# A change to a kernel

A Trainium2 kernel in Tile for eight cores. Each change is traced through the code before it is run; then its result is given, and at the end why.

## The inputs

From the reference program:

~~~python
kernel_name = 'mk_flamingo_gated_d1_seqx_r4_378b94'
~~~

The reference program's inputs, by name, type and shape, before any split over the cores:

~~~text
x: bfloat16 [16, 256, 256]
ctx_1024: bfloat16 [16, 256, 256]
g_xattn: bfloat16 [1]
g_ffn: bfloat16 [1]
L0_xattn_gamma_media: bfloat16 [256]
L0_xattn_beta_media: bfloat16 [256]
L0_xattn_gamma_lat: bfloat16 [256]
L0_xattn_beta_lat: bfloat16 [256]
L0_xattn_Wq: bfloat16 [256, 1024]
L0_xattn_bq: bfloat16 [1024]
L0_xattn_Wkv: bfloat16 [256, 2048]
L0_xattn_bkv: bfloat16 [2048]
L0_xattn_Wo: bfloat16 [1024, 256]
L0_xattn_bo: bfloat16 [256]
L0_ffn_Wg: bfloat16 [256, 8]
L0_ffn_bg: bfloat16 [8]
L0_ffn_W1: bfloat16 [8, 256, 1024]
L0_ffn_b1: bfloat16 [8, 1024]
L0_ffn_W2: bfloat16 [8, 1024, 256]
L0_ffn_b2: bfloat16 [8, 256]
~~~

## The kernel

This version passes the check below. Parts that the changes do not touch are left out, as marked.

~~~python
import ml_dtypes
import numpy as np
from concourse import bass, mybir
from concourse.libnrt import PhysicalAddress, get_dma_mask_from_physical, logical_to_physical_core_id
AF = mybir.ActivationFunctionType
OP = mybir.AluOpType
AX = mybir.AxisListType
BF = mybir.dt.bfloat16
F32 = mybir.dt.float32
F16 = mybir.dt.float16
I32 = mybir.dt.int32
EN = mybir.EngineType
EPS = 1e-5
RMAX = 1e18
H, DH, D, INNER, E, F = 8, 128, 256, 1024, 8, 1024
def input_shard_spec():
    s = (("core_a", "core_b", "hbm"), None, None)
    return {"x": s, "ctx_1024": s}
def kernel(tc, ins, outs):
    nc = tc.nc
    ins = {k: v[(slice(None),) * len(v.shape)] for k, v in ins.items()}
    out = outs[0][:, :, :]
    consts_np = np.concatenate([np.eye(128), np.tile(np.arange(8), (128, 1))], axis=1).astype(np.float32)
    bits_np = np.concatenate([np.eye(128), np.triu(np.ones((128, 128)), 1)], axis=1).astype(ml_dtypes.bfloat16)
    bits_d = nc.inline_tensor(bits_np, name="bits_c")
    consts_d = nc.inline_tensor(consts_np, name="consts_c")
    iota1_d = nc.inline_tensor(np.tile(np.arange(1, 513, dtype=np.float16), (128, 1)), name="iota1_c")
    with (
        tc.sbuf_pool(name="const", bufs=1) as cp,
        tc.sbuf_pool(name="work", bufs=2) as wp,
        tc.psum_pool(name="ps", bufs=3) as ps,
        tc.manual_schedule(),
    ):
        Kern(tc, nc, ins, out, cp, wp, ps, consts_d, iota1_d, bits_d).run()
class Kern:
    def __init__(self, tc, nc, ins, out, cp, wp, ps, consts_d, iota1_d, bits_d):
        self.tc, self.nc, self.ins, self.out = tc, nc, ins, out
        self.cp, self.wp, self.ps = cp, wp, ps
        self.consts_d, self.iota1_d, self.bits_d = consts_d, iota1_d, bits_d
        self.only = None
        self.side = []
    def big(self):
        return self.ps.tile([128, 2, 256], F32, name="st", tag="st")
    def od(self):
        return self.ps.tile([128, 512], F32, name="od", tag="od", bufs=2)
    def mm(self, shape, dt=F32):
        if self.only is not None:
            v = self.only[:, 0:int(np.prod(shape[1:]))]
            return v.rearrange("p (a c) -> p a c", a=shape[1]) if len(shape) == 3 else v
        return self.ps.tile(shape, dt, name="mm", tag="mm")
    def load(self):
        nc, cp, ins = self.nc, self.cp, self.ins
        sp, pool = nc.sync, nc.gpsimd
        self.xt = [cp.tile([128, 2, D], BF, name=f"xt{b}") for b in range(2)]
        self.ct = [cp.tile([128, 2, D], BF, name=f"ct{b}") for b in range(2)]
        self.zeros = cp.tile([128, 256], BF, name="zeros")
        nc.vector.memset(self.zeros[:], 0.0)
        xv = ins["x"].rearrange("b (n p) d -> b p n d", p=128)
        cv = ins["ctx_1024"].rearrange("b (n p) d -> b p n d", p=128)
        nc.scalar.preload_act_table_set("natural_log_exp_and_others")
        sp.dma_start(out=self.xt[0][:], in_=xv[0])
        sp.dma_start(out=self.ct[0][:], in_=cv[0])
        bits = cp.tile([128, 256], BF, name="bits")
        sp.dma_start(out=bits[:], in_=self.bits_d[:])
        self.identb, self.trib = bits[:, 0:128], bits[:, 128:256]
        rowsA = cp.tile([128, 128], BF, name="rowsA")
        rowsB = cp.tile([128, 128], BF, name="rowsB")
# ... lines 68 to 70 left out
        r0 = 0
        for nm, n, eng in (("L0_xattn_gamma_media", 2, sp), ("L0_xattn_beta_media", 2, pool), ("L0_xattn_gamma_lat", 2, sp),
                           ("L0_xattn_beta_lat", 2, pool), ("L0_xattn_bq", 8, pool)):
            eng.dma_start(out=rowsA[r0:r0 + n, :], in_=ins[nm].rearrange("(n p) -> n p", p=128))
            self.R[nm] = (0, r0)
            r0 += n
        r0 = 0
        for nm, n in (("L0_ffn_b1", 64), ("L0_ffn_b2", 16), ("L0_xattn_bkv", 16)):
            src = ins[nm]
            src = src.flatten() if len(src.shape) > 1 else src
            pool.dma_start(out=rowsB[r0:r0 + n, :], in_=src.rearrange("(n p) -> n p", p=128))
            self.R[nm] = (1, r0)
            r0 += n
        self.rows = (rowsA, rowsB)
        self.wkv = cp.tile([128, 2, 2 * INNER], BF, name="wkv")
        wkv = ins["L0_xattn_Wkv"].rearrange("(k p) n -> p k n", p=128)
        self.wq = cp.tile([128, 2, INNER], BF, name="wq")
        wq = ins["L0_xattn_Wq"].rearrange("(k p) n -> p k n", p=128)
        sp.dma_start(out=self.wkv[:, :, 0:INNER], in_=wkv[:, :, 0:INNER])
        sp.dma_start(out=self.wq[:], in_=wq)
        sp.dma_start(out=self.wkv[:, :, INNER:2 * INNER], in_=wkv[:, :, INNER:2 * INNER])
        sp.dma_start(out=self.xt[1][:], in_=xv[1])
        sp.dma_start(out=self.ct[1][:], in_=cv[1])
        consts = cp.tile([128, 136], F32, name="consts")
        sp.dma_start(out=consts[:], in_=self.consts_d[:])
        self.ident, self.iota8 = consts[:, 0:128], consts[:, 128:136]
        self.wo = cp.tile([128, 8, D], BF, name="wo")
        sp.dma_start(out=self.wo[:], in_=ins["L0_xattn_Wo"].rearrange("(k p) n -> p k n", p=128))
        ga = cp.tile([128, 2], BF, name="ga")
        for i, nm in enumerate(("g_xattn", "g_ffn")):
            sp.dma_start(out=ga[:, i:i + 1], in_=ins[nm].rearrange("(o n) -> o n", o=1).broadcast_to([128, 1]))
        self.bob = cp.tile([128, D], BF, name="bob")
        sp.dma_start(out=self.bob[:], in_=ins["L0_xattn_bo"].rearrange("(o n) -> o n", o=1).broadcast_to([128, D]))
        bg = cp.tile([128, E], BF, name="bg")
        sp.dma_start(out=bg[:], in_=ins["L0_ffn_bg"].rearrange("(o n) -> o n", o=1).broadcast_to([128, E]))
        wg = cp.tile([128, 2, E], BF, name="wg")
        sp.dma_start(out=wg[:], in_=ins["L0_ffn_Wg"].rearrange("(k p) n -> p k n", p=128))
        self.iota1 = cp.tile([128, 512], F16, name="iota1")
        sp.dma_start(out=self.iota1[:], in_=self.iota1_d[:])
        self.w1 = [cp.tile([128, 2, F], BF, name=f"w1_{e}") for e in range(E)]
        self.w2 = [cp.tile([128, 8, D], BF, name=f"w2_{e}") for e in range(E)]
        self.onesb = cp.tile([128, 128], BF, name="onesb")
        pool.memset(self.onesb[:], 1.0)
        self.wgf = cp.tile([128, 2, E], F32, name="wgf")
        pool.tensor_scalar(self.wgf[:], wg[:], 1.0 / (1.0 + 1e-6), None, OP.mult)
        self.wg = wg
        self.mx = [cp.tile([128, 2, 8], F32, name=f"mx{b}") for b in range(2)]
        self.OH = [cp.tile([128, 2, 2, E], F32, name=f"OH{b}") for b in range(2)]
        self.base = [cp.tile([128, E], F32, name=f"base{b}") for b in range(2)]
        self.bgf = cp.tile([128, E], F32, name="bgf")
        pool.tensor_scalar(self.bgf[:], bg[:], 1.0 / (1.0 + 1e-6), None, OP.mult)
        self.ga = ga
        self.tg = cp.tile([128, 2], F32, name="tg")
        self.cols = [cp.tile([128, 128], F32, name=f"cols{t}") for t in range(2)]
        self.kvT = cp.tile([128, 2, 1024], BF, name="kvT")
        self.vv = cp.tile([128, 8, INNER], BF, name="vv", tag="share")
        self.oT = cp.tile([128, H, 512], BF, name="oT")
        self.xr = cp.tile([128, 4, D], F32, name="xr")
        self.x2 = cp.tile([128, 4, D], F32, name="x2")
        self.yT = [cp.tile([128, 2, 768], BF, name=f"yT{b}") for b in range(2)]
        self.ye = [cp.tile([128, 2, 256], BF, name=f"ye{b}") for b in range(2)]
        self.xnb = [cp.tile([128, 2, D], BF, name=f"xnb{b}") for b in range(2)]
        self.pos1 = [cp.tile([128, 2, E], F32, name=f"pos1_{b}") for b in range(2)]
        self.ci = [cp.tile([128, 16], I32, name=f"ci{b}") for b in range(2)]
        self.bad = [cp.tile([128, 1], I32, name=f"bad{b}") for b in range(2)]
        self.rc = [cp.tile([128, 16], F32, name=f"rc{b}") for b in range(2)]
        self.pw = [[cp.tile([128, 2, 2], F32, name=f"{nm}{b}") for nm in ("w12", "s12")] for b in range(2)]
        self.passes = [(b, e) for b in range(2) for e in range(E)]
        self.parts, self.Ps, self.num = {}, {}, {}
        self.regs, self.sr, self.P_, self.xs, self.hT = {}, {}, {}, {}, {}
        self.q, self.k, self.S_, self.PT_, self.O_, self.T_ = {}, {}, {}, {}, {}, {}
    def load_expert(self, i):
        e = i // 2
        w, src = (self.w2[e], "L0_ffn_W2") if i % 2 else (self.w1[e], "L0_ffn_W1")
        self.nc.sync.dma_start(out=w[:], in_=self.ins[src][e].rearrange("(k p) n -> p k n", p=128))
    def col(self, nm, i, n=1):
        t, r0 = self.R[nm]
        return self.cols[t][:, r0 + i:r0 + i + n]
    def front_rest(self):
        yield from self.ln_steps(1)
        yield from self.bo_fold()
        yield from self.center_gate()
    def gap(self, n):
        for _ in range(n):
            yield
    def spawn(self, g):
        if self.only is None:
            self.side.append(g)
        else:
            for _ in g:
                pass
    def tick(self, n=1):
        for _ in range(n):
            while self.side:
                g = self.side.pop(0)
                try:
                    next(g)
                    self.side.append(g)
                    break
                except StopIteration:
                    pass
    def drain(self):
        while self.side:
            self.tick()
    def warm(self, n):
        p = self.big()
        for _ in range(n):
            self.nc.tensor.matmul(p[:, 0, :], self.zeros[:, 0:128], self.zeros[:], start=True, stop=True)
    def make_cols(self, t):
        nc = self.nc
        pc = self.mm([128, 128], BF)
        nc.tensor.transpose(pc[:], self.rows[t][:], self.identb[:])
        nc.vector.tensor_copy(self.cols[t][:], pc[:])
    def make_tg(self):
        nc, tg = self.nc, self.tg
        nc.scalar.activation(tg[:], self.ga[:], AF.Exp, scale=2.0)
        nc.vector.tensor_scalar(tg[:], tg[:], 1.0, None, OP.add)
        nc.vector.reciprocal(tg[:], tg[:])
        nc.vector.tensor_scalar(tg[:], tg[:], -2.0, 1.0, OP.mult, OP.add)
    def bo_fold(self):
        nc = self.nc
        bvb = self.wp.tile([128, 8, 128], BF, name="bvb", tag="ys")
        nc.gpsimd.tensor_copy(bvb[:], self.col("L0_xattn_bkv", 8, 8)[:, :, None].broadcast_to([128, 8, 128]))
        yield
        p = self.mm([128, D])
        for h in range(H):
            nc.tensor.matmul(p[:], bvb[:, h, :], self.wo[:, h, :], start=h == 0, stop=h == 7)
        t = self.wp.tile([128, D], F32, name="tbo", tag="r", bufs=6)
        nc.vector.tensor_tensor(t[:], p[:], self.bob[:], OP.add)
        yield
        nc.vector.tensor_scalar(t[:], t[:], self.tg[:, 0:1], None, OP.mult)
        yield
        for n in range(4):
            nc.gpsimd.tensor_tensor(self.xr[:, n, :], t[:], self.xt[n // 2][:, n % 2, :], OP.add)
            yield
    def center_gate(self):
        nc = self.nc
        p = self.mm([128, E])
        for k in range(2):
            nc.tensor.matmul(p[:], self.onesb[:], self.wg[:, k, :], start=k == 0, stop=k == 1)
        nc.vector.scalar_tensor_tensor(self.wgf[:], p[:, None, :].broadcast_to([128, 2, E]), -1.0 / D / (1.0 + 1e-6), self.wgf[:],
                                       OP.mult, OP.add)
        yield
    def ln_steps(self, b):
        nc, wp = self.nc, self.wp
        srcs = [(self.xt[b], 0), (self.xt[b], 1), (self.ct[b], 0), (self.ct[b], 1)]
        mv = wp.tile([128, 4, 2], F32, name="mv4")
        for i, (t, n) in enumerate(srcs):
            st = wp.tile([128, 6], F32, name="st6", bufs=4)
# ... lines 220 to 223 left out
        rs = wp.tile([128, 4], F32, name="rs4")
# ... lines 225 to 231 left out
        xh = wp.tile([128, 4, D], BF, name="xh", tag="xn", bufs=1)
# ... lines 233 to 236 left out
        pt = self.mm([128, 2, 2, 256], BF)
        for w, nm in enumerate(("lat", "media")):
# ... lines 239 to 241 left out
        for w, nm in enumerate(("lat", "media")):
# ... lines 243 to 247 left out
    def ln_first(self):
        nc, wp = self.nc, self.wp
        srcs = [(self.xt[0], 0), (self.xt[0], 1), (self.ct[0], 0), (self.ct[0], 1)]
        mv = wp.tile([128, 4, 2], F32, name="mv4")
        sts = [wp.tile([128, 6], F32, name="st6", bufs=4) for _ in srcs]
        def stats(i):
            t, n = srcs[i]
            nc.vector.bn_stats(sts[i][:], t[:, n, :])
        def aggr(i):
            nc.vector.bn_aggr(mv[:, i, :], sts[i][:])
# ... lines 258 to 264 left out
        rs = wp.tile([128, 4], F32, name="rs4")
# ... lines 266 to 273 left out
        xh = wp.tile([128, 4, D], BF, name="xh", tag="xn", bufs=1)
        evac = []
        for w, nm in enumerate(("lat", "media")):
            pt = [self.mm([128, 256], BF), self.ps.tile([128, 256], BF, name="st", tag="st")]
# ... lines 278 to 305 left out
    def kproj(self, u):
        nc = self.nc
        b, h = divmod(u, 8)
        k_ = self.wp.tile([128, 512], BF, name="k", bufs=4)
        p = self.mm([128, 512])
        for k in range(2):
            nc.tensor.matmul(p[:], self.wkv[:, k, h * 128:(h + 1) * 128], self.kvT[:, k, b * 512:(b + 1) * 512],
                             start=k == 0, stop=k == 1)
        nc.vector.tensor_copy(k_[:], p[:])
        self.k[u] = k_
        self.tick(2)
    def qproj(self, u):
        nc = self.nc
        b, h = divmod(u, 8)
        q = self.wp.tile([128, 256], BF, name="q", bufs=4)
        p = self.mm([128, 512])
        for k in range(2):
            nc.tensor.matmul(p[:, 0:256], self.wq[:, k, h * 128:(h + 1) * 128], self.kvT[:, k, b * 512 + 256:(b + 1) * 512],
                             start=k == 0, stop=k == 1)
        nc.scalar.activation(q[:], p[:, 0:256], AF.Identity, bias=self.col("L0_xattn_bq", h))
        self.q[u] = q
    def score(self, u, hf):
        nc = self.nc
        q, k_ = self.q[u], self.k[u]
        if hf == 0:
            self.PT_[u] = self.wp.tile([128, 4, 256], BF, name="PT", bufs=4)
        PT = self.PT_[u]
        s = self.big()
        for j in range(2):
            jt = 2 * hf + j
            nc.tensor.matmul(s[:, j, :], k_[:, jt * 128:(jt + 1) * 128], q[:], start=True, stop=True)
        nc.scalar.activation(PT[:, 2 * hf:2 * hf + 2, :], s[:], AF.Exp, scale=DH ** -0.5)
    def add1(self, u):
        t1 = self.wp.tile([128, 2, 256], BF, name="t1", bufs=2)
        PT = self.PT_[u]
        (self.nc.gpsimd if u < 14 else self.nc.vector).tensor_tensor(t1[:], PT[:, 0:2, :], PT[:, 2:4, :], OP.add)
        self.T_[u] = t1
    def add2(self, u):
        t1 = self.T_.pop(u)
        t2 = self.wp.tile([128, 256], BF, name="t2", bufs=2)
        self.nc.vector.tensor_tensor(t2[:], t1[:, 0, :], t1[:, 1, :], OP.add)
        self.S_[u] = t2
        self.tick(2)
    def av(self, u):
        nc = self.nc
        b, h = divmod(u, 8)
        PT, t2 = self.PT_.pop(u), self.S_.pop(u)
        o = self.od()
        nc.tensor.matmul(o[:, 256:512], self.onesb[:], t2[:], start=True, stop=True)
        for j in range(4):
            nc.tensor.matmul(o[:, 0:256], self.vv[:, 4 * b + j, h * 128:(h + 1) * 128], PT[:, j, :], start=j == 0, stop=j == 3)
        r = self.wp.tile([128, 256], F32, name="r", tag="r", bufs=6)
        nc.scalar.activation(r[:], o[:, 256:512], AF.Ln)
        self.O_[u] = (o, r)
        self.tick(2 if u > 7 else 1)
    def rexp(self, u):
        b, h = divmod(u, 8)
        r = self.O_[u][1]
        self.nc.scalar.activation(r[:], r[:], AF.Exp, scale=-1.0)
        self.nc.sync.dma_start(out=self.rc[b][16 * h:16 * h + 16, :], in_=r[0:1, :])
    def norm(self, u):
        b, h = divmod(u, 8)
        o, r = self.O_.pop(u)
        self.nc.vector.tensor_tensor(self.oT[:, h, b * 256:(b + 1) * 256], o[:, 0:256], r[:], OP.mult)
        self.tick(2)
    def project_out(self, n):
        nc = self.nc
        p = self.mm([128, D])
        for h in range(H):
            nc.tensor.matmul(p[:], self.oT[:, h, n * 128:(n + 1) * 128], self.wo[:, h, :], start=h == 0, stop=h == 7)
        nc.vector.scalar_tensor_tensor(self.x2[:, n, :], p[:], self.tg[:, 0:1], self.xr[:, n, :], OP.mult, OP.add)
    def project_part(self, hs):
        for n in (2, 3):
            if n not in self.parts:
                self.parts[n] = self.mm([128, 512])
            p = self.parts[n]
            for h in hs:
                self.nc.tensor.matmul(p[:, 0:D], self.oT[:, h, n * 128:(n + 1) * 128], self.wo[:, h, :], start=h == 0, stop=False)
    def project_rest(self, n):
        nc, p, h = self.nc, self.parts.pop(n), H - 1
        nc.tensor.matmul(p[:, 0:D], self.oT[:, h, n * 128:(n + 1) * 128], self.wo[:, h, :], start=False, stop=True)
        nc.vector.scalar_tensor_tensor(self.x2[:, n, :], p[:, 0:D], self.tg[:, 0:1], self.xr[:, n, :], OP.mult, OP.add)
    def newton(self, rs, v):
        nc, wp = self.nc, self.wp
        nc.vector.tensor_scalar(rs[:].bitcast(I32), v[:].bitcast(I32), -0.5, float(0x5F376908), OP.mult, OP.add)
        yield
        nt = wp.tile([128, 2], F32, name="nt2")
        for c in (1.5008789, 1.5000006):
            nc.vector.scalar_tensor_tensor(nt[:], rs[:], -0.5, rs[:], OP.mult, OP.mult)
            yield
            nc.vector.tensor_tensor(nt[:], nt[:], v[:], OP.mult)
            yield
            nc.vector.scalar_tensor_tensor(rs[:], nt[:], c, rs[:], OP.add, OP.mult)
            yield
    def route(self, b):
        nc, wp = self.nc, self.wp
        x2 = self.x2
        mv = wp.tile([128, 2, 2], F32, name="mv2")
        t = self.mm([128, 2, 256])
        for i in range(2):
            st = wp.tile([128, 6], F32, name="st6", bufs=4)
# ... lines 407 to 412 left out
        xT = wp.tile([128, 2, 256], F32, name="xT", bufs=1)
        nc.scalar.copy(xT[:], t[:])
        v = wp.tile([128, 2], F32, name="ve2")
        nc.vector.tensor_scalar(v[:], mv[:, :, 1], EPS, None, OP.add)
        yield
        rs = wp.tile([128, 2], F32, name="rs2")
        g = self.mm([128, 2, E])
        dots = [(i, k) for i in range(2) for k in range(2)]
        def dot():
            i, k = dots.pop(0)
            nc.tensor.matmul(g[:, i, :], xT[:, k, i * 128:(i + 1) * 128], self.wgf[:, k, :], start=k == 0, stop=k == 1)
        if b == 0:
# ... lines 425 to 427 left out
            yield from self.gap(2)
            while dots:
                dot()
        else:
            yield from self.newton(rs, v)
            yield from self.gap(2)
            while dots:
                dot()
                yield
        gs = wp.tile([128, 2, E], F32, name="gs")
        for i in range(2):
            nc.vector.scalar_tensor_tensor(gs[:, i, :], g[:, i, :], rs[:, i:i + 1], self.bgf[:], OP.mult, OP.add)
            yield
        mx, OH, base = self.mx[b], self.OH[b], self.base[b]
        ix = wp.tile([128, 2, 8], mybir.dt.uint32, name="ix")
        for i in range(2):
# ... lines 444 to 448 left out
        ixf = wp.tile([128, 2, 2], F32, name="ixf")
        nc.vector.tensor_copy(ixf[:], ix[:, :, 0:2])
        yield
        nc.vector.tensor_tensor(OH[:], self.iota8[:, None, None, :].broadcast_to([128, 2, 2, E]),
                                ixf[:, :, :, None].broadcast_to([128, 2, 2, E]), OP.is_equal)
        yield
        M = wp.tile([128, 2, E], BF, name="M")
        nc.vector.tensor_tensor(M[:], OH[:, :, 0, :], OH[:, :, 1, :], OP.add)
        yield
        for i in range(2):
            nc.vector.tensor_scalar(self.xnb[b][:, i, :], x2[:, 2 * b + i, :], mv[:, i, 0:1], rs[:, i:i + 1], OP.subtract, OP.mult)
            yield
        yield from self.gap(12 if b else 2)
        C = self.mm([128, 3, E])
        for i in range(2):
            nc.tensor.matmul(C[:, 2, :], self.onesb[:], M[:, i, :], start=i == 0, stop=i == 1)
        nc.tensor.matmul(C[:, 0, :], self.trib[:], M[:, 0, :], start=True, stop=True)
        nc.tensor.matmul(C[:, 1, :], self.onesb[:], M[:, 0, :], start=True, stop=False)
        nc.tensor.matmul(C[:, 1, :], self.trib[:], M[:, 1, :], start=False, stop=True)
        ci = self.ci[b]
        N = wp.tile([128, E], F32, name="N")
        nc.vector.tensor_copy(N[:], C[:, 2, :])
        yield
        nc.vector.tensor_scalar(ci[:, 0:E], C[:, 2, :], 1.0, None, OP.max)
        yield
        inc = wp.tile([128, E], F32, name="inc")
        nc.vector.tensor_tensor_scan(inc[:], self.onesb[:, 0:E], N[:], 0.0, OP.mult, OP.add)
        yield
        nc.vector.scalar_tensor_tensor(self.pos1[b][:], C[:, 0:2, :], 1.0, M[:], OP.add, OP.mult)
        yield
        nc.vector.tensor_tensor(ci[:, 8:16], inc[:], N[:], OP.subtract)
        yield
        nc.vector.tensor_tensor(base[:], inc[:], N[:], OP.subtract)
        if b == 0:
            self.spawn(self.pairs(0))
        yield
    def pairs(self, b):
        nc, wp = self.nc, self.wp
        mx, OH, base = self.mx[b], self.OH[b], self.base[b]
        dw = wp.tile([128, 2], F32, name="dw")
        nc.vector.tensor_tensor(dw[:], mx[:, :, 0], mx[:, :, 1], OP.subtract)
        yield
        w12 = self.pw[b][0]
        nc.scalar.activation(dw[:], dw[:], AF.Tanh if b else AF.Exp, scale=0.5 if b else -1.0)
        sl = wp.tile([128, 2, E], F32, name="sl")
        nc.vector.tensor_tensor(sl[:], self.pos1[b][:], base[:, None, :].broadcast_to([128, 2, E]), OP.add)
        yield
        if b:
            nc.vector.tensor_scalar(w12[:, :, 0], dw[:], 0.5, 0.5, OP.mult, OP.add)
        else:
            nc.vector.tensor_scalar(dw[:], dw[:], 1.0, None, OP.add)
            yield
            nc.vector.reciprocal(w12[:, :, 0], dw[:])
        yield
        so = wp.tile([128, 2, 2, E], F32, name="so")
        nc.vector.tensor_tensor(so[:], OH[:], sl[:, :, None, :].broadcast_to([128, 2, 2, E]), OP.mult)
        yield
        nc.vector.tensor_scalar(w12[:, :, 1], w12[:, :, 0], -1.0, 1.0, OP.mult, OP.add)
        yield
        nc.vector.tensor_reduce(self.pw[b][1][:], so[:], AX.X, OP.add)
        yield
        nc.vector.tensor_scalar(w12[:], w12[:], self.tg[:, 1:2], None, OP.mult)
        yield
    def check_denominators(self, b):
        nc, wp = self.nc, self.wp
        good = wp.tile([128, 2, 16], F32, name="good")
# ... lines 515 to 517 left out
        yield
        nc.vector.tensor_tensor(good[:, 0, :], good[:, 0, :], good[:, 1, :], OP.mult)
        yield
        gsum = wp.tile([128, 1], F32, name="gsum")
        nc.vector.tensor_reduce(gsum[:], good[:, 0, :], AX.X, OP.add)
        yield
        gb = wp.tile([128, 1], BF, name="gb")
        nc.vector.tensor_copy(gb[:], gsum[:])
        yield
        yield from self.gap(10)
        p = self.mm([128, 1])
        nc.tensor.matmul(p[:], self.onesb[:], gb[:], start=True, stop=True)
        nc.vector.tensor_scalar(self.bad[b][:], p[:], 2047.5, None, OP.is_lt)
        yield
    def make_Pw(self, b, i, eng):
        for _ in self.Pw_steps(b, i, eng):
            pass
    def Pw_steps(self, b, i, eng):
        if i == 0:
            self.Ps[b] = self.wp.tile([128, 2, 512], BF, name="Ps")
        w12, s12 = self.pw[b]
        Pw = self.wp.tile([128, 2, 512], BF, name="Pw", bufs=2)
        for c in range(2):
            eng.tensor_scalar(Pw[:, c, :], self.iota1[:], s12[:, i, c:c + 1], w12[:, i, c:c + 1], OP.is_equal, OP.mult)
            yield
        eng.tensor_tensor(self.Ps[b][:, i, :], Pw[:, 0, :], Pw[:, 1, :], OP.add)
    def load_vals(self, b):
        return self.nc.values_load_multi_w_load_instructions(
            self.ci[b][0:1, 0:E], engines=[EN.PE, EN.Activation, EN.DVE], min_val=1, max_val=256,
            skip_runtime_bounds_check_because="counts over 256 tokens, clamped to at least 1")[1]
    def load_bases(self, b):
        return self.nc.values_load_multi_w_load_instructions(
            self.ci[b][0:1, E:2 * E], engines=[EN.DVE], min_val=0, max_val=512,
            skip_runtime_bounds_check_because="exclusive sums of counts that add up to 512")[1]
    def load_regs(self, b):
        return [self.load_vals(b), self.load_bases(b)]
    def moves(self, j):
        nc = self.nc
        b, e = self.passes[j]
        n = self.regs[b][0][e]
        par = 2 * (j % 4)
        r = {}
        for nm, eng in (("pe", nc.tensor), ("a", nc.scalar), ("v", nc.vector)):
            if nm not in self.num:
                self.num[nm] = {v: eng.to_reg(v) for v in ((0, 1) if nm == "pe" else (1, 2, 256))}
            k = self.num[nm]
            shapes = ([(k[1], n)], [(k[0], n)] if nm == "pe" else [(k[1], n), (k[256], k[2])])
            r[nm], r[nm + "2"] = eng.shape_register(par), eng.shape_register(par + 1)
            eng.move_shape([r[nm], r[nm + "2"]], list(shapes))
        return r
    def safe_softmax(self, b):
        nc, wp = self.nc, self.wp
        scale = DH ** -0.5
        self.only = self.ps.tile([128, 512], F32, name="mm", tag="mm")
        pt = self.ps.tile([128, 4, 256], BF, name="st", tag="st")
        o = self.od()
        q = wp.tile([128, 256], BF, name="q", bufs=4)
        k_ = wp.tile([128, 512], BF, name="k", bufs=4)
        P = wp.tile([128, 2, 256], BF, name="Pf", tag="t1")
        PT = wp.tile([128, 4, 256], BF, name="PT", bufs=4)
        nm = wp.tile([128, 1], F32, name="nm", bufs=1)
        sm = wp.tile([128, 1], F32, name="sm", bufs=1)
        t, r0 = self.R["L0_xattn_bq"]
        with self.tc.For_i(0, H) as h:
            hs = bass.ds(h * 128, 128)
            s = self.mm([128, 512])
            for k in range(2):
                nc.tensor.matmul(s, self.wkv[:, k, hs], self.kvT[:, k, b * 512:(b + 1) * 512], start=k == 0, stop=k == 1)
            nc.vector.tensor_copy(k_[:], s)
            for k in range(2):
                nc.tensor.matmul(s[:, 0:256], self.wq[:, k, hs], self.kvT[:, k, b * 512 + 256:(b + 1) * 512], start=k == 0, stop=k == 1)
            nc.vector.tensor_scalar(q[:], s[:, 0:256], self.cols[t][:, bass.ds(h + r0, 1)], None, OP.add)
            for it in range(2):
                nc.tensor.matmul(s, q[:, it * 128:(it + 1) * 128], k_[:], start=True, stop=True)
                nc.vector.tensor_reduce(nm[:], s, AX.X, OP.max, negate=True)
                nc.vector.tensor_scalar(nm[:], nm[:], scale, None, OP.mult)
                nc.scalar.activation(P[:], s.rearrange("p (a c) -> p a c", a=2), AF.Exp, bias=nm[:], scale=scale, accum_out=sm[:])
                nc.vector.reciprocal(sm[:], sm[:])
                nc.vector.tensor_scalar(P[:], P[:], sm[:], None, OP.mult)
                for j in range(4):
                    nc.tensor.transpose(pt[:, j, it * 128:(it + 1) * 128], P[:, j // 2, (j % 2) * 128:(j % 2 + 1) * 128], self.identb[:])
            nc.vector.tensor_copy(PT[:], pt[:])
            for j in range(4):
                nc.tensor.matmul(o[:, 0:256], self.vv[:, 4 * b + j, hs], PT[:, j, :], start=j == 0, stop=j == 3)
# ... lines 602 to 604 left out
        for _ in self.route(b):
            pass
        nc.scalar.preload_act_table_set("silu_and_others")
        self.only = None
    def guard(self, b):
        nc = self.nc
        _, (bad,) = nc.values_load_multi_w_load_instructions(
            self.bad[b][0:1, 0:1], min_val=0, max_val=1, skip_runtime_bounds_check_because="a comparison's result")
        with self.tc.If(bad != 0, preferred_fallthrough_block=True):
            self.safe_softmax(b)
    def onehot(self, j):
        nc, wp = self.nc, self.wp
        b, e = self.passes[j]
        r = self.sr[j] = self.moves(j)
        P = self.P_[j] = wp.tile([128, 2, 256], BF, name="Pm", bufs=3)
        for i in range(2):
            nc.vector.tensor_scalar(P[:, i, :].shape_from_register(r["v"]), self.iota1[:, 0:256].shape_from_register(r["v"]),
                                    self.pos1[b][:, i, e:e + 1], None, OP.is_equal)
            self.tick()
    def gather(self, j):
        nc, wp = self.nc, self.wp
        b, e = self.passes[j]
        r, P = self.sr[j], self.P_.pop(j)
        xg = self.mm([128, 2, 256])
        for k in range(2):
            for i in range(2):
                nc.tensor.matmul(xg[:, k, :].shape_from_register(r["pe"]), self.xnb[b][:, i, k * 128:(k + 1) * 128],
                                 P[:, i, :].shape_from_register(r["pe"]), start=i == 0, stop=i == 1)
        xs = self.xs[j] = wp.tile([128, 2, 256], BF, name="xs", bufs=2)
        if b == 0 and e:
            nc.scalar.activation(xs[:].shape_from_register(r["a2"]), xg[:].shape_from_register(r["a2"]), AF.Identity)
        else:
            nc.vector.tensor_copy(xs[:].shape_from_register(r["v2"]), xg[:].shape_from_register(r["v2"]))
        self.tick()
    def up(self, j):
        nc, wp = self.nc, self.wp
        b, e = self.passes[j]
        r, xs = self.sr[j], self.xs.pop(j)
        hT = self.hT[j] = wp.tile([128, 8, 256], BF, name="hT", bufs=2)
        t, r0 = self.R["L0_ffn_b1"]
        for g in range(4):
            p = self.big()
            fold = g == 3 or (b == 0 and g == 1)
            for q in range(2):
                m = 2 * g + q
                o = p[:, q, :]
                if fold:
                    row = r0 + e * 8 + m
                    nc.tensor.matmul(o.shape_from_register(r["pe"]), self.rows[t][:],
                                     self.identb[:, row:row + 1].broadcast_to([128, 256]).shape_from_register(r["pe2"]), start=True, stop=False)
                for k in range(2):
                    nc.tensor.matmul(o.shape_from_register(r["pe"]), self.w1[e][:, k, m * 128:(m + 1) * 128],
                                     xs[:, k, :].shape_from_register(r["pe"]), start=k == 0 and not fold, stop=k == 1)
            if fold:
                nc.scalar.activation(hT[:, 2 * g:2 * g + 2, :].shape_from_register(r["a2"]), p[:].shape_from_register(r["a2"]), AF.Silu)
            else:
                for q in range(2):
                    m = 2 * g + q
                    nc.scalar.activation(hT[:, m, :].shape_from_register(r["a"]), p[:, q, :].shape_from_register(r["a"]), AF.Silu,
                                         bias=self.col("L0_ffn_b1", e * 8 + m))
            yield
    def down(self, j):
        nc = self.nc
        b, e = self.passes[j]
        r, hT = self.sr[j], self.hT.pop(j)
        ye = self.ye[j % 2]
        t, r0 = self.R["L0_ffn_b2"]
        o = self.od()[:].rearrange("p (d n) -> p d n", d=2)
        for dm in range(2):
            y = o[:, dm, :]
            row = r0 + e * 2 + dm
            nc.tensor.matmul(y.shape_from_register(r["pe"]), self.rows[t][:],
                             self.identb[:, row:row + 1].broadcast_to([128, 256]).shape_from_register(r["pe2"]), start=True, stop=False)
            for m in range(8):
                nc.tensor.matmul(y.shape_from_register(r["pe"]), self.w2[e][:, m, dm * 128:(dm + 1) * 128],
                                 hT[:, m, :].shape_from_register(r["pe"]), start=False, stop=m == 7)
                if m == 3 or (m == 7 and dm == 0):
                    yield
        if b == 0 and e < 6:
            nc.scalar.activation(ye[:].shape_from_register(r["a2"]), o.shape_from_register(r["a2"]), AF.Identity)
        else:
            nc.vector.tensor_copy(ye[:].shape_from_register(r["v2"]), o.shape_from_register(r["v2"]))
        self.tick()
        nc.vector.tensor_copy(self.yT[b][:, :, bass.ds(self.regs[b][1][e], 256)], ye[:])
        self.tick()
        yield
    def ffn_pass(self, j, prev=True, ahead=True, hooks={}, late=False):
        up = self.up(j)
        dn = self.down(j - 1) if prev else iter(())
        for g in range(4):
            if late and g == 0:
                self.onehot(j + 1)
            next(up)
            next(dn, None)
            if g == (2 if late else 1) and ahead:
                self.gather(j + 1)
            if g == 2 and ahead and j + 2 < len(self.passes) and not (j + 2 == E):
                self.onehot(j + 2)
            self.tick(2)
            if g in hooks:
                hooks[g]()
        for _ in up:
            pass
        for _ in dn:
            pass
    def ptrans(self, Ps):
        nc, wp = self.nc, self.wp
        pt = self.mm([128, 4, 256], BF)
        for c in range(4):
            for i in range(2):
                nc.tensor.transpose(pt[:, c, i * 128:(i + 1) * 128], Ps[:, i, c * 128:(c + 1) * 128], self.identb[:])
        PsT = wp.tile([128, 4, 256], BF, name="PsT")
        nc.vector.tensor_copy(PsT[:], pt[:])
        return PsT
    def combine(self, b, PsT):
        nc, wp = self.nc, self.wp
        yT = self.yT[b]
        ys = wp.tile([128, 4, 256], BF, name="ys", tag="ys")
        for q in range(2):
            pt = self.mm([128, 2, 256], BF)
            for c in range(2):
                for k in range(2):
                    nc.tensor.transpose(pt[:, c, k * 128:(k + 1) * 128], yT[:, k, (2 * q + c) * 128:(2 * q + c + 1) * 128], self.identb[:])
            (nc.scalar.copy if b and q else nc.vector.tensor_copy)(ys[:, 2 * q:2 * q + 2, :], pt[:])
        mine = self.cp.tile([128, 2, D], BF, name=f"mine{b}")
        yield
        for i in range(2):
            p = self.mm([128, 512])
            for c in range(4):
                nc.tensor.matmul(p[:, 0:D], PsT[:, c, i * 128:(i + 1) * 128], ys[:, c, :], start=c == 0, stop=c == 3)
            nc.vector.tensor_tensor(mine[:, i, :], p[:, 0:D], self.x2[:, 2 * b + i, :], OP.add)
        self.send(b, mine)
        yield
    def send(self, b, mine):
        tc, nc = self.tc, self.nc
        parts = [slice(0, 1), slice(1, 2)] if b else [slice(0, 2)]
        ev = [self.every[:, b, :, q, :] for q in parts]
        with tc.collective(replica_groups=[list(range(8))], shared_outs=ev, sems=len(parts), alternate_barrier_sems=True) as cc:
            for arm in tc.SwitchCoreId([EN.Pool], n=128):
                rank = arm.logical % 8
                first = arm.logical - rank
                root = PhysicalAddress.from_phys(logical_to_physical_core_id(first, 0))
                if rank:
                    mask = get_dma_mask_from_physical(arm.pa.phys, root.phys)
                    for e, q, sem in zip(ev, parts, cc.sems):
                        cc.remote_dma(e[:, rank], mine[:, q, :], remote_sem=sem, pid=root.pnc, routing_id=root.rid, dma_engine_mask=mask)
                else:
                    cc.wait_entry_barrier(synchronizes=ev)
                    total = sum(get_dma_mask_from_physical(logical_to_physical_core_id(first + r, 0), root.phys).bit_count() for r in range(1, 8))
                    for e, sem in zip(ev, cc.sems):
                        cc.wait_inc(sem, total, acquire=[e])
        ov = self.out.rearrange("(r c) (n p) d -> c p r n d", c=2, p=128)
        nc.sync.dma_start(out=ov[b][:, 0], in_=mine[:])
        for n in range(2):
            nc.sync.dma_start(out=ov[b][:, 1:8, n, :], in_=self.every[:, b, 1:8, n, :])
    def run(self):
        nc = self.nc
        self.load()
        for b in range(2):
            nc.gpsimd.memset(self.yT[b][:].rearrange("p k n -> p (k n)").bitcast(mybir.dt.uint32), 0)
            nc.gpsimd.memset(self.ye[b][:].rearrange("p k n -> p (k n)").bitcast(mybir.dt.uint32), 0)
        def step(*gens):
            for g in gens:
                next(g, None)
        self.ln_first()
        vq = [(0, jt, c) for c in range(2) for jt in range(4)] + [(1, jt, c) for c in range(2) for jt in range(4)]
        for u in range(-3, 16):
# ... lines 772 to 787 left out
            if u + 3 < 16:
                self.qproj(u + 3)
            for _ in range(0 if u == -3 else 2 if u < 0 else 1):
                if vq:
                    self.proj_v(*vq.pop(0))
            if u >= 14:
                self.drain()
                self.project_part(range(5) if u == 14 else (5,))
            if u >= 0:
                self.av(u)
# ... lines 798 to 801 left out
            if u == 4:
                pass
            if u == 8:
                self.drain()
# ... lines 806 to 813 left out
        nc.scalar.preload_act_table_set("silu_and_others")
        PsT = {}
        self.guard(0)
        self.warm(6)
        self.regs[0] = [self.load_vals(0), None]
        self.onehot(0)
        self.norm(15)
        self.onehot(1)
        self.gather(0)
        for n in (2, 3):
            self.project_rest(n)
        self.regs[0][1] = self.load_bases(0)
        self.make_Pw(0, 0, nc.gpsimd)
        self.make_Pw(0, 1, nc.gpsimd)
        def tr(b):
            PsT[b] = self.ptrans(self.Ps[b])
        for j in range(2 * E):
            hooks = {}
            if j == 0:
                hooks[0] = lambda: self.side.append(self.route(1))
            if j == 3:
                self.side.append(self.check_denominators(1))
            if j == E - 2:
                self.drain()
                self.guard(1)
                self.every = self.cp.tile([128, 2, 8, 2, D], BF, name="every", tag="share")
                nc.gpsimd.memset(self.every[:].rearrange("p b r n d -> p (b r n d)").bitcast(mybir.dt.uint32), 0)
                self.side.append(self.pairs(1))
            if j == E - 1:
# ... lines 843 to 846 left out
            if j in (E + 3, E + 4, E + 5):
                hooks[3] = lambda: next(p1, None)
            if j == E + 1:
                c0 = self.combine(0, PsT[0])
                hooks[2] = lambda: next(c0)
            if j == E + 2:
                hooks[2] = lambda: next(c0)
            if j == 2 * E - 1:
                hooks[1] = lambda: tr(1)
            if j == E:
                self.drain()
                self.make_Pw(1, 0, nc.gpsimd)
            self.ffn_pass(j, prev=j > 0, ahead=j + 1 < 2 * E, hooks=hooks, late=j == E - 1)
        for _ in self.down(2 * E - 1):
            pass
        for _ in self.combine(1, PsT[1]):
            pass
~~~

## The check

Each version is built for the chip and then run in the instruction-level simulator with its race detector on. The run must end, and the outputs must be finite and agree with the reference within bounds. A version can fail by a data race, a semaphore race, a deadlock, NaN or inf, wrong values, a read of memory that it has not written, or a refusal by the build. The simulator fills memory that was never written with NaN and refuses most reads of bytes that still belong to an earlier tile. Tile gives a tile its slot at its first write; tiles of one tag take their slots in the order in which the code first writes them, while other ready work may be reordered; a deadlock over slots is found when the kernel is built. The race detector takes semaphore waits and drains, with what follows from them, as order. Queue order serves between TensorE's matmuls and transposes, except in the row-tile case below; on another engine it does not order a compute instruction's write after an earlier compute instruction's read, whatever the distance. It also counts as data races, when nothing orders them, two engines on one PSUM bank and 32-partition quadrant, reads included; two matmuls from different row tiles of one tiling mode into one bank and quadrant; and two Pool instructions in which different Q7 cores both read or both write the same 16 partitions, the cores being counted from each operand's start partition. A wait on an engine's compute instruction covers its earlier compute instructions. Most reads of SBUF or PSUM bytes last written under another tensor's name are refused, padding included.

## Change 1, to the kernel above

~~~diff
--- before.py
+++ after.py
@@ -24,7 +24,7 @@
     bits_np = np.concatenate([np.eye(128), np.triu(np.ones((128, 128)), 1)], axis=1).astype(ml_dtypes.bfloat16)
     bits_d = nc.inline_tensor(bits_np, name="bits_c")
     consts_d = nc.inline_tensor(consts_np, name="consts_c")
-    iota1_d = nc.inline_tensor(np.tile(np.arange(1, 513, dtype=np.float16), (128, 1)), name="iota1_c")
+    iota1_d = nc.inline_tensor(np.tile(np.arange(1, 769, dtype=np.float16), (128, 1)), name="iota1_c")
     with (
         tc.sbuf_pool(name="const", bufs=1) as cp,
         tc.sbuf_pool(name="work", bufs=2) as wp,
@@ -105,8 +105,10 @@
         sp.dma_start(out=bg[:], in_=ins["L0_ffn_bg"].rearrange("(o n) -> o n", o=1).broadcast_to([128, E]))
         wg = cp.tile([128, 2, E], BF, name="wg")
         sp.dma_start(out=wg[:], in_=ins["L0_ffn_Wg"].rearrange("(k p) n -> p k n", p=128))
-        self.iota1 = cp.tile([128, 512], F16, name="iota1")
+        self.iota1 = cp.tile([128, 768], F16, name="iota1")
         sp.dma_start(out=self.iota1[:], in_=self.iota1_d[:])
+        self.b2b = cp.tile([128, D], BF, name="b2b")
+        sp.dma_start(out=self.b2b[:], in_=ins["L0_ffn_b2"][E - 1:E, :].broadcast_to([128, D]))
         self.w1 = [cp.tile([128, 2, F], BF, name=f"w1_{e}") for e in range(E)]
         self.w2 = [cp.tile([128, 8, D], BF, name=f"w2_{e}") for e in range(E)]
         self.onesb = cp.tile([128, 128], BF, name="onesb")
@@ -131,7 +133,7 @@
         self.ye = [cp.tile([128, 2, 256], BF, name=f"ye{b}") for b in range(2)]
         self.xnb = [cp.tile([128, 2, D], BF, name=f"xnb{b}") for b in range(2)]
         self.pos1 = [cp.tile([128, 2, E], F32, name=f"pos1_{b}") for b in range(2)]
-        self.ci = [cp.tile([128, 16], I32, name=f"ci{b}") for b in range(2)]
+        self.ci = [cp.tile([128, 17], I32, name=f"ci{b}") for b in range(2)]
         self.bad = [cp.tile([128, 1], I32, name=f"bad{b}") for b in range(2)]
         self.rc = [cp.tile([128, 16], F32, name=f"rc{b}") for b in range(2)]
         self.pw = [[cp.tile([128, 2, 2], F32, name=f"{nm}{b}") for nm in ("w12", "s12")] for b in range(2)]
@@ -481,6 +483,13 @@
         nc.vector.tensor_tensor(base[:], inc[:], N[:], OP.subtract)
         if b == 0:
             self.spawn(self.pairs(0))
+        else:
+            yield
+            nc.vector.memset(base[:, E - 1:E], 512.0)
+            d2 = wp.tile([128, 1], F32, name="d2")
+            nc.vector.tensor_scalar(d2[:], N[:, E - 1:E], 128.5, 255.0, OP.is_gt, OP.mult)
+            yield
+            nc.vector.tensor_scalar(ci[:, 16:17], d2[:], 1.0, None, OP.add)
         yield
     def pairs(self, b):
         nc, wp = self.nc, self.wp
@@ -533,14 +542,15 @@
         for _ in self.Pw_steps(b, i, eng):
             pass
     def Pw_steps(self, b, i, eng):
+        W = 768 if b else 512
         if i == 0:
-            self.Ps[b] = self.wp.tile([128, 2, 512], BF, name="Ps")
+            self.Ps[b] = self.wp.tile([128, 2, 768], BF, name="Ps")
         w12, s12 = self.pw[b]
-        Pw = self.wp.tile([128, 2, 512], BF, name="Pw", bufs=2)
+        Pw = self.wp.tile([128, 2, 768], BF, name="Pw", bufs=2)
         for c in range(2):
-            eng.tensor_scalar(Pw[:, c, :], self.iota1[:], s12[:, i, c:c + 1], w12[:, i, c:c + 1], OP.is_equal, OP.mult)
-            yield
-        eng.tensor_tensor(self.Ps[b][:, i, :], Pw[:, 0, :], Pw[:, 1, :], OP.add)
+            eng.tensor_scalar(Pw[:, c, 0:W], self.iota1[:, 0:W], s12[:, i, c:c + 1], w12[:, i, c:c + 1], OP.is_equal, OP.mult)
+            yield
+        eng.tensor_tensor(self.Ps[b][:, i, 0:W], Pw[:, 0, 0:W], Pw[:, 1, 0:W], OP.add)
     def load_vals(self, b):
         return self.nc.values_load_multi_w_load_instructions(
             self.ci[b][0:1, 0:E], engines=[EN.PE, EN.Activation, EN.DVE], min_val=1, max_val=256,
@@ -549,6 +559,14 @@
         return self.nc.values_load_multi_w_load_instructions(
             self.ci[b][0:1, E:2 * E], engines=[EN.DVE], min_val=0, max_val=512,
             skip_runtime_bounds_check_because="exclusive sums of counts that add up to 512")[1]
+    def load_tail(self):
+        _, (d2,) = self.nc.values_load_multi_w_load_instructions(
+            self.ci[1][0:1, 16:17], engines=[EN.PE, EN.DVE], min_val=1, max_val=256,
+            skip_runtime_bounds_check_because="either 1 or 256")
+        self.d2 = {}
+        for nm, eng in (("pe", self.nc.tensor), ("v", self.nc.vector)):
+            self.d2[nm] = eng.shape_register(0)
+            eng.move_shape([self.d2[nm]], [[(self.num[nm][1], d2)]])
     def load_regs(self, b):
         return [self.load_vals(b), self.load_bases(b)]
     def moves(self, j):
@@ -640,7 +658,7 @@
         nc, wp = self.nc, self.wp
         b, e = self.passes[j]
         r, xs = self.sr[j], self.xs.pop(j)
-        hT = self.hT[j] = wp.tile([128, 8, 256], BF, name="hT", bufs=2)
+        hT = self.hT[j] = self.hl if j == 2 * E - 1 else wp.tile([128, 8, 256], BF, name="hT", bufs=2)
         t, r0 = self.R["L0_ffn_b1"]
         for g in range(4):
             p = self.big()
@@ -707,18 +725,18 @@
             pass
         for _ in dn:
             pass
-    def ptrans(self, Ps):
-        nc, wp = self.nc, self.wp
-        pt = self.mm([128, 4, 256], BF)
-        for c in range(4):
-            for i in range(2):
-                nc.tensor.transpose(pt[:, c, i * 128:(i + 1) * 128], Ps[:, i, c * 128:(c + 1) * 128], self.identb[:])
-        PsT = wp.tile([128, 4, 256], BF, name="PsT")
-        nc.vector.tensor_copy(PsT[:], pt[:])
+    def ptrans(self, b):
+        nc, wp, Ps = self.nc, self.wp, self.Ps[b]
+        PsT = wp.tile([128, 6, 256], BF, name="PsT")
+        for c0, n in ((0, 4), (4, 2))[:b + 1]:
+            pt = self.mm([128, 4, 256], BF)
+            for c in range(n):
+                for i in range(2):
+                    nc.tensor.transpose(pt[:, c, i * 128:(i + 1) * 128], Ps[:, i, (c0 + c) * 128:(c0 + c + 1) * 128], self.identb[:])
+            nc.vector.tensor_copy(PsT[:, c0:c0 + n, :], pt[:, 0:n, :])
         return PsT
-    def combine(self, b, PsT):
-        nc, wp = self.nc, self.wp
-        yT = self.yT[b]
+    def ytrans(self, b):
+        nc, wp, yT = self.nc, self.wp, self.yT[b]
         ys = wp.tile([128, 4, 256], BF, name="ys", tag="ys")
         for q in range(2):
             pt = self.mm([128, 2, 256], BF)
@@ -726,6 +744,37 @@
                 for k in range(2):
                     nc.tensor.transpose(pt[:, c, k * 128:(k + 1) * 128], yT[:, k, (2 * q + c) * 128:(2 * q + c + 1) * 128], self.identb[:])
             (nc.scalar.copy if b and q else nc.vector.tensor_copy)(ys[:, 2 * q:2 * q + 2, :], pt[:])
+        return ys
+    def finale(self, PsT):
+        nc, wp = self.nc, self.wp
+        hT, w2 = self.hT.pop(2 * E - 1), self.w2[E - 1]
+        A, B = self.od()[:, 0:D], self.big()[:].rearrange("p a c -> p (a c)")[:, 0:D]
+        nc.tensor.matmul(B.shape_from_register(self.d2["pe"]), self.onesb[0:1, :], self.b2b[0:1, :].shape_from_register(self.d2["pe"]),
+                         start=True, stop=False)
+        def dots(ms):
+            for m in ms:
+                nc.tensor.matmul(B.shape_from_register(self.d2["pe"]), hT[:, m, 128:256], w2[:, m, :].shape_from_register(self.d2["pe"]),
+                                 start=False, stop=m == 7)
+                nc.tensor.matmul(A, hT[:, m, 0:128], w2[:, m, :], start=m == 0, stop=m == 7)
+        dots(range(6))
+        ys = self.ytrans(1)
+        dots((6, 7))
+        yl = self.yl
+        nc.vector.tensor_copy(yl[:, 1, :].shape_from_register(self.d2["v"]), B.shape_from_register(self.d2["v"]))
+        nc.vector.tensor_tensor(yl[:, 0, :], A, self.b2b[:], OP.add)
+        acc = [self.mm([128, 512]) for _ in range(2)]
+        for i in range(2):
+            for c in range(4):
+                nc.tensor.matmul(acc[i][:, 0:D], PsT[:, c, i * 128:(i + 1) * 128], ys[:, c, :], start=c == 0, stop=False)
+        mine = self.cp.tile([128, 2, D], BF, name="mine1")
+        for i in range(2):
+            for c in (1, 0):
+                nc.tensor.matmul(acc[i][:, 0:D], PsT[:, 4 + c, i * 128:(i + 1) * 128], yl[:, c, :], start=False, stop=c == 0)
+            nc.vector.tensor_tensor(mine[:, i, :], acc[i][:, 0:D], self.x2[:, 2 + i, :], OP.add)
+        self.send(1, mine)
+    def combine(self, b, PsT):
+        nc, wp = self.nc, self.wp
+        ys = self.ytrans(b)
         mine = self.cp.tile([128, 2, D], BF, name=f"mine{b}")
         yield
         for i in range(2):
@@ -826,7 +875,7 @@
         self.make_Pw(0, 0, nc.gpsimd)
         self.make_Pw(0, 1, nc.gpsimd)
         def tr(b):
-            PsT[b] = self.ptrans(self.Ps[b])
+            PsT[b] = self.ptrans(b)
         for j in range(2 * E):
             hooks = {}
             if j == 0:
@@ -856,8 +905,11 @@
             if j == E:
                 self.drain()
                 self.make_Pw(1, 0, nc.gpsimd)
+                self.hl = self.cp.tile([128, 8, 256], BF, name="hl")
+                self.yl = self.cp.tile([128, 2, 256], BF, name="yl")
+                for t in (self.hl, self.yl):
+                    nc.gpsimd.memset(t[:].rearrange("p k n -> p (k n)").bitcast(mybir.dt.uint32), 0)
+            if j == 2 * E - 1:
+                self.load_tail()
             self.ffn_pass(j, prev=j > 0, ahead=j + 1 < 2 * E, hooks=hooks, late=j == E - 1)
-        for _ in self.down(2 * E - 1):
-            pass
-        for _ in self.combine(1, PsT[1]):
-            pass
+        self.finale(PsT[1])
~~~

### Trace

1. The hunks in order.
 - `iota1_d` and `iota1` grow from 512 to 768 fp16 columns.
 - A new tile `b2b` [128, 256] is filled by DMA from row `E - 1` of `L0_ffn_b2`.
 - `ci` gains column 16.
 - `route(1)` sets `base[:, 7]` to 512 and writes 1 or 256 to `ci[:, 16:17]`, through a work tile `d2`.
 - `Ps` and `Pw` widen to 768; batch 0 uses 512 of it.
 - `load_tail` loads a value on PE and DVE and rewrites shape register 0.
 - `up(15)` writes `hl` in place of a work tile.
 - `ptrans` makes six blocks for batch 1.
 - `ytrans` is split from `combine`; `finale` replaces `down(15)` and `combine(1)`, using one `od`, one `st` and four `mm` tiles.
 - `run` allocates and clears `hl` and `yl`, and calls `load_tail` and `finale`.

2. iota1. `np.arange(1, 769, dtype=np.float16)` holds integers below 2048, which fp16 represents exactly. Source and tile are both [128, 768]. `onehot` still slices `0:256`. Closed.

3. b2b. `("L0_ffn_b2", 16)` counts 16 rows of 128, so 2048 values, which is 8 × 256. The flatten in `load` and the expert index on the weights fit an [8, 256] tensor. The row [1, 256] broadcasts to 128 partitions on the DRAM side; a source may repeat. The SP queue cannot cast, but `bg`, `bob` and `wg` reach BF tiles on that same queue, so a BF input is the consistent reading.

4. Slots of expert 7. `sl = pos1 + base` gives 513 to 512 + N7 for its chosen tokens. Column s of `iota1` holds s + 1, so token position p (from 0) selects column 512 + p. Block 4 of `PsT` then covers positions 0–127 and block 5 positions 128–255. An unchosen token is multiplied by zero in `OH`. `ci[:, 8:16]` comes from `inc - N`, not from `base`, so dynamic offsets stay in 0..512. The memset follows the write of `base` on DVE, and `pairs(1)` is appended only after `drain` and `guard(1)`. A fallback rerun of `route(1)` executes the same new lines. Closed.

5. The count. N7 = 128 gives 0 × 255 + 1 = 1; N7 = 129 gives 256. This lies within `min_val=1, max_val=256`. With 1, only column 0 of `B` is produced, and tokens 128 onward have no weight in `PsT`. No value is lost.

6. Can shape register 0 still be in use? `moves(12)` has par 0, and its last users are in `down(12)`, traced in `ffn_pass(13)`. Pass 13 uses 2 and 3, pass 14 uses 4 and 5, pass 15 uses 6 and 7. `load_tail` runs before `ffn_pass(15)`, after all of pass 12. `self.num["pe"][1]` and `self.num["v"][1]` both exist. The one-entry list `[[(..., d2)]]` has the nesting of `list(shapes)`. Closed.

7. hl. It is allocated at j = 8 and cleared through a uint32 view; `up(15)` writes columns 0 to n − 1 of each of eight rows, with n = N7 clamped to at least 1. The rest is zero, so reads of `0:128` and `128:256` never meet unwritten memory. `down(14)` still pops its own `hT[14]`.

8. Ps, Pw and PsT. For batch 0, `ptrans` takes one group, and `combine(0)` reads blocks 0–3 only. For batch 1, W = 768 writes all columns, and groups (0,4) and (4,2) fill all six blocks. Each PSUM tile is at most 4 × 256 × 2 = 2048 bytes, one bank. The second group reads `pt[:, 0:2, :]`, which was written by its four transposes.

9. PSUM in `finale`. Pools are st 3, od 2, mm 3: eight banks. `ytrans` takes two mm tiles, then `acc` two more; the fourth waits for an earlier mm tile whose reader precedes the accumulating matmuls. No circular wait. `A` and `B` lie in different banks, so interleaving does not clear either group's bits.

10. The first write of B has K = 1: `onesb[0:1, :]` against `b2b[0:1, :]`, followed by K = 128 matmuls into the same bank. Is it a row-tile conflict? Both start at partition 0. If K = 1 is placed in a 32-row tile, the K = 128 matmuls are another tiling mode, and the check counts different row tiles of one mode. Queue order then serves. Out [128, d2], stationary [1, 128] and moving [1, d2] agree. Closed.

11. yl. The memset clears both halves. DVE copies d2 columns of `B` into half 1, and all of `A` plus `b2b` into half 0, with one PSUM input each. Columns beyond d2 stay zero. `acc` starts at c = 0 of the four `ys` blocks, continues with `yl` 1 then 0, and stops at c = 0; `x2[:, 2 + i]` is added once. Bias appears once in each half.

12. yT. Experts 0–6 write 256 columns at their bases, at most to 768; earlier memsets fill the remainder. Columns 0–511 not selected by `Ps` are finite and weigh zero.

13. Space, per partition. Growth: hl 4096, yl 1024, b2b 512, iota1 512, and 2048 each for the two slots of `Ps`, `Pw` and `PsT`: 12288, besides d2 and ci. Const, unpadded: loads and projection weights through wg 23124, iota1 and b2b 2048, w1 and w2 65536, small state 1832, kvT 4096, vv/every 16384, oT 8192, xr and x2 8192, yT 6144, ye and xnb 4096, control state 464, mine 2048, hl and yl 5120: 147276. Work, large tags: ys 4096, r 6144, xn 2048, k 4096, q 2048, PT 8192, t1 2048, t2 1024, xT 2048, Ps 6144, Pw 6144, Pm 3072, xs 2048, hT 8192, PsT 6144: 63488. Sum 210764.

14. Small work tags add about 1984 with 32-byte rounding, and rounding of small const tiles about 244: 212992. The Trainium skill's SBUF page puts usable space at about 208 KiB, or 212992. The visible total just reaches it without exceeding it. Tiles in the left-out parts of `ln_steps`, `ln_first`, `route` and `load` cannot be counted, so refusal remains possible but is not shown.

15. Weighing. Slots, registers, initialisation and accumulation all close. The riskiest new access is the partial read of `B` and `hl`, closed by the memsets over `hl` and `yl` and by the single value that sizes `B`'s writes and its read. The remaining risk is space, at the limit by the visible count. The forecast is a pass, with moderate confidence.

Verdict before the run: it passes the check (chance of passing: 60 in 100).

### Result

The version was refused by the build.

~~~text
AssertionError: this matmul with shape_from_register operands is refused. Verified on hardware, with 128 partitions in rhs and in out at tile_position (0, 0): bf16 without a perf_mode; fp8 DoubleRow / DoubleRowSwInterleave without is_transpose. Got perf_mode=None, rhs dtype bfloat16, 1 partitions in rhs and 128 in out at (0, 0), is_transpose=false on TRN2
~~~

## Trying a fix

The build accepts a bf16 matmul with `shape_from_register` operands only with 128 partitions in rhs and in out. The refused one has 1 partition in rhs and 128 in out: in `finale` the change opens `B` with `self.onesb[0:1, :]` against `self.b2b[0:1, :]`, so the contraction covers one partition. The product itself is right, 1 times the bias in every row. One repair puts the same bias in all 128 rows from a 128-partition rhs. `b2b` already holds the row on every partition, so rhs can be its full height and only the stationary operand needs another tile: `onesb` at full height would sum 128 copies, whereas `identb` gives each output row exactly one. The matmuls in `dots` already use full `hT` and `w2` operands, so no other printed line has this slip.

~~~diff
--- before.py
+++ after.py
@@ -750,5 +750,5 @@
         hT, w2 = self.hT.pop(2 * E - 1), self.w2[E - 1]
         A, B = self.od()[:, 0:D], self.big()[:].rearrange("p a c -> p (a c)")[:, 0:D]
-        nc.tensor.matmul(B.shape_from_register(self.d2["pe"]), self.onesb[0:1, :], self.b2b[0:1, :].shape_from_register(self.d2["pe"]),
+        nc.tensor.matmul(B.shape_from_register(self.d2["pe"]), self.identb[:], self.b2b[:].shape_from_register(self.d2["pe"]),
                          start=True, stop=False)
         def dots(ms):
~~~

Rhs and out now both have 128 partitions, and identity times `b2b` is the bias exactly, so `B` starts as intended for `d2` of 1 or 256. Both operands are fully written, and no tile is added. The risk left is what the refusal may have hidden: the visible space count already reaches 212992 bytes with some lines left out, so an allocation refusal could follow. The slot, register and accumulation arguments otherwise hold. Chance of passing: 75 in 100.

The patched version was refused by the build.

~~~text
ValueError: Not enough space for pool "work" with 63.9375 kb per partition, max_allocated=0 in MemoryType.SB. There was 63.78125 kb per partition left
Pool allocated at kernel.py:30
~~~

### A second try, on top of the first

The first fault is gone; the allocation limit that it hid now shows. Pool `work` needs 63.9375 KiB, or 65472 bytes, per partition, which is the 63488 of step 13 plus the 1984 of step 14. After `const`, 63.78125 KiB, or 65312 bytes, is left, so 160 bytes are missing. The change set this off: among other growth, it widened `PsT` from 2048 to 3072 bytes in each of two slots. A repair must free at least 160 bytes without shortening overlapping lifetimes. `PsT[0]` is last read by the second `next(c0)`, a hook of pass 10, while `PsT[1]` is first written by `tr(1)` in pass 15. They never need to live together, so `bufs=1` suffices and frees 3072 bytes. `Ps` is less clear, because the line that transposes `Ps[0]` is left out.

~~~diff
--- before.py
+++ after.py
@@ -728,5 +728,5 @@
     def ptrans(self, b):
         nc, wp, Ps = self.nc, self.wp, self.Ps[b]
-        PsT = wp.tile([128, 6, 256], BF, name="PsT")
+        PsT = wp.tile([128, 6, 256], BF, name="PsT", bufs=1)
         for c0, n in ((0, 4), (4, 2))[:b + 1]:
             pt = self.mm([128, 4, 256], BF)
~~~

The pool falls to 62400 bytes against 65312 available, leaving 2912. The new slot wait makes the DVE copy in `tr(1)` wait for the matmuls of `combine(0)`, which the code places five passes earlier on TensorE, so no circular wait forms. Fallback code uses no `PsT`. What remains is a run-time fault in the tail that the build refusals hid, such as a register load or a race; the trace found none. Chance of passing: 82 in 100.

The patched version passed the check.

The run confirms that the build accepts both repairs and that the check passes; the patched version was not run on a chip. Identity over 128 equal rows cures the refusal for the check with the same bias. `bufs=1` was tested only together with it, and cures the space fault. It gives up the second `PsT` slot, so `tr(1)`'s first copy must wait for `combine(0)`'s last reads, an overlap that the printed order does not use.

## Why change 1 failed

Two rules of the build decide this case, each read from its message. A bf16 matmul without a perf_mode may take `shape_from_register` operands at (0, 0) only with 128 partitions in rhs and in out. A contraction over one partition is otherwise no fault, so the rule belongs to the register-shaped form. Before the change, the bias matmuls in `up` and `down` met it: `self.rows[t][:]` spans 128 partitions, and a broadcast column of `identb` picks the row.

The second rule is that the SBUF pools open at the same time, here `const` and `work`, must together fit in the space per partition; a pool is refused when it exceeds what the earlier open pools left. Every slot of a tag counts at the size of its largest tile, whether or not two tiles ever live together. Before the change the total was smaller by more than 12288 bytes, which left ample room. The second refusal appeared only once the matmul had been accepted, since the first one had stopped the build.

On a chip. The build refuses this version, so no program exists and nothing reaches a chip.

The trace in hindsight. Step 10 went wrong. It quoted the right matmul, with "K = 1", and asked only about row tiles, queue order and whether [128, d2], [1, 128] and [1, d2] agree; "Closed" then assumed that a register-shaped operand may have any partition count. The printed code held a warning: the other register-shaped matmuls, in `gather`, `up`, `down` and the `dots` of `finale`, have 128 partitions in rhs and out. That contrast made the new form the riskiest operand; step 15 chose the partial reads of `B` and `hl` instead.

Steps 13 and 14 named the second risk but read it too kindly. Their work total, 63488 + 1984 = 65472 bytes, is what the second message reports. Their const total, 147276 + 244 = 147520, would leave 65472 of the 212992; the message left 65312, which is 160 bytes less. A total exactly at a limit given only as about 208 KiB spoke for a refusal rather than for a pass.

To carry over. When a change adds a bf16 matmul with `shape_from_register` operands, count the partitions of rhs and out against the 128 that the builder accepts at (0, 0); a one-row bias slice fails. A stationary operand that picks one row gives the same sum if all 128 rows are finite, and an identity does so where every row holds the bias, as in `b2b`. When a space count lands exactly on the limit with tiles left uncounted, expect a refusal.
